# A change to a kernel

A Trainium2 kernel in Tile. Each change is traced through the code before it is run; then its result is given, and at the end why.

## The inputs

The reference program's inputs, by name, type and shape:

~~~text
x: float32 [3125, 256]
src: int32 [53125]
dst: int32 [53125]
edge_weight: float32 [53125]
L0_gnn_W0: float32 [128, 256]
L0_gnn_b0: float32 [128]
L0_gnn_W1: float32 [128, 128]
L0_gnn_b1: float32 [128]
L0_mix_wq: float32 [256, 256]
L0_mix_wk: float32 [256, 256]
L0_mix_wv: float32 [256, 256]
L0_mix_wo: float32 [256, 256]
L0_mix_bo: float32 [256]
L0_mix_ln_k_g: float32 [64]
L0_mix_ln_k_b: float32 [64]
L0_mix_ln_v_g: float32 [64]
L0_mix_ln_v_b: float32 [64]
L0_ffn_gate_w: float32 [256, 8]
L0_ffn_gate_b: float32 [8]
L0_ffn_w1: float32 [8, 256, 1024]
L0_ffn_b1: float32 [8, 1024]
L0_ffn_w2: float32 [8, 1024, 256]
L0_ffn_b2: float32 [8, 256]
~~~

## The kernel

This version passes the check below. Parts that the changes do not touch are left out, as marked.

~~~python
from contextlib import ExitStack
import concourse.bass as bass
import concourse.tile as tile
from concourse import mybir
from concourse.masks import make_identity
from concourse._compat import with_exitstack
FP = mybir.dt.float32
BF = mybir.dt.bfloat16
I32 = mybir.dt.int32
AF = mybir.ActivationFunctionType
ALU = mybir.AluOpType
AX = mybir.AxisListType
PSUM = bass.MemoryType.PSUM
P = 128
N = 3125
D = 256
HD = 128
NE = 53125
NT = 25
NP = NT * P
LAST = N - (NT - 1) * P
SW = 512
STRIPS = [(0, 4), (4, 4), (8, 4), (12, 4), (16, 4), (20, 3), (23, 2)]
EL = 125
EK = NE // EL
EW = 5
NWIN = EK // EW
DUMP = NP * NP
GR = 5
NG = N // GR
GC = 125
NC = NG // GC
SLOT = 128
# ... lines 34 to 39 stand in the diff
BIG = 4
LOW = 208
F = 1024
FC = F // P
XROWS = NEXP * CAP
AHEAD = 10
FILL = 3
EARLY_AT = 3
EARLY = 2
# ... lines 49 to 55 left out
def gps_layer(ctx: ExitStack, tc: tile.TileContext, a: dict, out: bass.AP):
# ... lines 57 to 60 left out
    adj_rows = adj[0 : NP * NP].rearrange("(c r) one -> c (r one)", r=NP)
    const = ctx.enter_context(tc.tile_pool(name="const", bufs=1))
    keep = ctx.enter_context(tc.tile_pool(name="keep", bufs=1))
    small = ctx.enter_context(tc.tile_pool(name="small", bufs=3))
    ps_acc = ctx.enter_context(tc.tile_pool(name="ps_acc", bufs=2, space=PSUM))
    ps_mm = ctx.enter_context(tc.tile_pool(name="ps_mm", bufs=2, space=PSUM))
    def acc(side):
        return ps_acc.tile([P, SW], FP, tag=f"acc{side % 2}", name=f"acc{side % 2}")
    mm_pools = [ps_mm]
    held = {}
    def mm():
        mm_pools.append(mm_pools.pop(0))
        return mm_pools[-1].tile([P, SW], FP, tag="mm", name="mm")
    ident = const.tile([P, P], FP)
# ... lines 75 to 88 stand in the diff
        t = small.tile([P, 4], FP, tag="nt", name="nt")[:, :nt]
        nc.vector.tensor_scalar(v, var, EPS, None, op0=ALU.add)
        nc.vector.tensor_scalar(h, v.bitcast(I32), 1, None, op0=ALU.arith_shift_right)
        nc.vector.tensor_scalar(
            dst.bitcast(I32), h, -1.0, float(0x5F3759DF), op0=ALU.mult, op1=ALU.add
        )
        for _ in range(3):
            nc.vector.scalar_tensor_tensor(t, dst, -0.5, dst, op0=ALU.mult, op1=ALU.mult)
            nc.vector.tensor_tensor(t, t, v, ALU.mult)
            nc.vector.scalar_tensor_tensor(dst, t, 1.5, dst, op0=ALU.add, op1=ALU.mult)
    def transposed(dst, src, nt):
        for d in range(2):
            pt = mm()
            for j in range(nt):
                nc.tensor.transpose(
                    pt[:, j * P : (j + 1) * P], src[:, j, d * P : (d + 1) * P], ident
                )
            nc.scalar.copy(dst[:, d, : nt * P], pt[:, : nt * P])
    def softmax(dst, src, nt, w):
        mx = small.tile([P, 4], FP, tag="mx", name="mx")
        nc.vector.tensor_reduce(mx[:, :nt], src, AX.X, ALU.max)
        nc.vector.tensor_tensor(
            dst, src, mx[:, :nt, None].to_broadcast([P, nt, w]), ALU.subtract
        )
        nc.scalar.activation(dst, dst, AF.Exp)
        sm = small.tile([P, 4], FP, tag="sm", name="sm")
        nc.vector.tensor_reduce(sm[:, :nt], dst, AX.X, ALU.add)
        nc.vector.reciprocal(sm[:, :nt], sm[:, :nt])
        nc.vector.tensor_tensor(
            dst, dst, sm[:, :nt, None].to_broadcast([P, nt, w]), ALU.mult
        )
    def general():
        with ExitStack() as ph:
            build = ph.enter_context(tc.tile_pool(name="g_build", bufs=1))
            wide = ph.enter_context(tc.tile_pool(name="g_wide", bufs=4))
            junk = ph.enter_context(tc.tile_pool(name="g_junk", bufs=2))
            win = ph.enter_context(tc.tile_pool(name="g_win", bufs=4))
            zero = build.tile([P, NP], FP)
            nc.vector.memset(zero, 0.0)
            def key_of(dst, t_src, t_dst):
                ri = build.tile([EL, EK], I32, tag="ri", name="ri")
                ci = build.tile([EL, EK], I32, tag="ci", name="ci")
                nc.sync.dma_start(ri, t_src)
                nc.sync.dma_start(ci, t_dst)
                rf = build.tile([EL, EK], FP, tag="rf", name="rf")
                cf = build.tile([EL, EK], FP, tag="cf", name="cf")
                nc.vector.tensor_copy(rf, ri)
                nc.vector.tensor_copy(cf, ci)
                nc.vector.scalar_tensor_tensor(
                    dst, cf, float(NP), rf, op0=ALU.mult, op1=ALU.add
                )
            key_f = build.tile([EL, EK], FP)
            key_of(key_f, a["src"], a["dst"])
            nc.sync.dma_start(keys.rearrange("(p k) -> p k", k=EK), key_f)
            key_c = build.tile([EL, EK], FP)
            key_of(key_c, a["src_c"], a["dst_c"])
            di = build.tile([EL, EK], I32)
            nc.gpsimd.iota(
                di.rearrange("p (w j) -> p w j", j=EW), pattern=[[0, NWIN], [EL, EW]],
                base=DUMP, channel_multiplier=1,
            )
            to_dump = build.tile([EL, EK], FP)
            nc.vector.tensor_copy(to_dump, di)
            nc.vector.tensor_sub(to_dump, to_dump, key_c)
            ei = build.tile([EL, EW * EL], I32)
            nc.gpsimd.iota(ei, pattern=[[1, EW * EL]], base=0, channel_multiplier=-1)
            later = build.tile([EL, EW * EL], BF)
            nc.vector.tensor_scalar(later, ei, 0.0, None, op0=ALU.is_gt)
            sums = build.tile([EL, EK], FP)
            idx = build.tile([EL, EK], I32)
            for t in range(NT):
                nc.gpsimd.dma_start(adj_rows[t * P : (t + 1) * P, :], zero)
            nc.gpsimd.dma_start(
                adj[NP * NP :].rearrange("(p f) one -> p (f one)", p=P), zero[:, :EW]
            )
            def window(w):
                kb = wide.tile([P, EW * EL], FP, tag="kb", name="kb")
                vb = wide.tile([P, EW * EL], FP, tag="vb", name="vb")
                nc.sync.dma_start(kb, rows_all(keys, w * EW * EL, EW * EL))
                nc.sync.dma_start(vb, rows_all(a["edge_weight"], w * EW * EL, EW * EL))
                seen = win.tile([EL, EW], FP, tag="seen", name="seen")
                for j in range(EW):
                    k = w * EW + j
                    key = key_c[:, k : k + 1]
                    n = (j + 1) * EL
                    jk = junk.tile([EL, EW * EL], FP, tag="jk", name="jk")
                    nc.vector.scalar_tensor_tensor(
                        jk[:, :n], kb[:EL, :n], key, vb[:EL, :n], op0=ALU.is_equal, op1=ALU.mult,
                        accum_out=sums[:, k : k + 1],
                    )
                    n = (EW - j) * EL
                    jb = junk.tile([EL, EW * EL], BF, tag="jb", name="jb")
                    nc.vector.scalar_tensor_tensor(
                        jb[:, :n], kb[:EL, j * EL :], key, later[:, :n], op0=ALU.is_equal,
                        op1=ALU.mult, accum_out=seen[:, j : j + 1],
                    )
                cols = slice(w * EW, (w + 1) * EW)
                nc.vector.scalar_tensor_tensor(
                    seen, seen, 0.0, to_dump[:, cols], op0=ALU.is_gt, op1=ALU.mult
                )
                nc.vector.tensor_add(idx[:, cols], seen, key_c[:, cols])
                for k in range(w * EW, (w + 1) * EW):
# ... lines 191 to 197 left out
                    if k > w * EW:
                        tc.declare_no_dep(
                            sc.ins, group=f"window{w}", reason="cells of a window are distinct"
# ... lines 201 to 205 left out
    def load_part(pool, s, q):
        t0, nt = STRIPS[s]
        c0, w = t0 * P, min(nt * P, N - t0 * P)
        at = pool.tile([P, CH, SW], FP, tag="at", name="at")
        r0, full = q * CH * P, min(CH, (N - q * CH * P) // P)
# ... lines 211 to 214 left out
        if full < CH:
            nc.sync.dma_start(at[:LAST, full, :w], adj_rows[r0 + full * P : N, c0 : c0 + w])
        return at
    def multiply(ps, stationary, s, c, a_rows):
        t0, nt = STRIPS[s]
        w = min(nt * P, N - t0 * P)
        k = P if c < NT - 1 else LAST
        for d in range(len(ps)):
            nc.tensor.matmul(
                ps[d][:, :w], stationary(c, d)[:k], a_rows[:k, :w],
                start=(c == 0), stop=(c == NT - 1),
            )
    def load_constants():
# ... lines 228 to 232 left out
        nc.sync.dma_start(b0, a["b0"].rearrange("(p one) -> p one", one=1))
# ... lines 234 to 242 left out
        for i, name in enumerate(("ln_k_g", "ln_v_g", "ln_k_b", "ln_v_b")):
# ... lines 244 to 256 left out
        tok = const.tile([P, NT], I32)
        nc.gpsimd.iota(tok, pattern=[[P, NT]], base=0, channel_multiplier=1)
        s_idx = const.tile([P, NT], I32)
# ... lines 260 to 263 left out
        key_base = const.tile([1, NEXP], FP)
        nc.vector.tensor_copy(key_base, ki)
        held.update(
            w0T=w0T, w1T=w1T, b0=b0, b1=b1, gate_b=gate_b, gate_c=gate_c, ones=ones, upto=upto,
            rev=rev, qi=qi, run=run, tok=tok, s_idx=s_idx, key_base=key_base, ln=ln,
        )
        def finish():
            pm = mm()
            for d in range(2):
# ... lines 273 to 283 stand in the diff
    def layer(net, runs):
        xa = keep.tile([P, NT, D], FP, tag="xa", name="xa")
# ... lines 286 to 295 stand in the diff
            mv = small.tile([P, 4, 2], FP, tag="mv", name="mv")[:, :nt, :]
            for j in range(nt):
                st = small.tile([P, 6], FP, tag="st", name="st")
                nc.vector.bn_stats(st, xa[:, t0 + j, :])
                nc.vector.bn_aggr(mv[:, j, :], st)
            rs = small.tile([P, 4], FP, tag="rs", name="rs")[:, :nt]
            nc.scalar.activation(rs, mv[:, :, 1], AF.Sqrt, bias=eps_t, scale=1.0)
            mid[s] = mv, rs
        def norm_b(s):
            t0, nt = STRIPS[s]
            mv, rs = mid[s]
            nc.vector.reciprocal(rs, rs)
            nmr = small.tile([P, 4], FP, tag="nmr0", name="nmr0")[:, :nt]
            nc.vector.scalar_tensor_tensor(
                nmr, mv[:, :, 0], -1.0, rs, op0=ALU.mult, op1=ALU.mult
            )
            for j in range(nt):
                nc.scalar.activation(
# ... lines 314 to 345 stand in the diff
            ti = find.tile([P, NG], I32)
            nc.gpsimd.iota(ti, pattern=[[GR, NG]], base=0, channel_multiplier=0)
            gi = find.tile([P, NC], I32)
            nc.gpsimd.iota(gi, pattern=[[GR * GC, NC]], base=0, channel_multiplier=GR)
            si = find.tile([P, P], I32)
            nc.gpsimd.iota(si, pattern=[[1, P]], base=0, channel_multiplier=0)
            thr = find.tile([P, NG], FP)
            nc.vector.tensor_copy(thr, ti)
            g_thr = build.tile([P, NC], FP)
# ... lines 355 to 372 stand in the diff
                nc.tensor.matmul(
                    p[:GC, : EK + 2], part[:, c * GC : (c + 1) * GC], tab, start=True, stop=True
                )
                nc.vector.scalar_tensor_tensor(
                    lt, p[:GC, :EK], g_thr[:GC, one], ones_f[:GC], op0=ALU.is_lt,
                    op1=ALU.mult, accum_out=start[:, one],
                )
                nc.vector.tensor_tensor(start[:, one], start[:, one], p[:GC, EK + 1 :][:, :1], ALU.add)
                nc.vector.tensor_scalar(
                    start_i[:, one], start[:, one], float(NE - SLOT), 0.0, op0=ALU.min, op1=ALU.max
                )
            sources, targets = (
# ... lines 385 to 391 stand in the diff
                ends = prep.tile([GC, 2, SLOT], I32, tag="ends", name="ends")
                for dst, of in (
                    (ends[:, 0, :], sources), (ends[:, 1, :], targets), (q[:, 3, :], weights)
                ):
                    nc.gpsimd.indirect_dma_start(
                        out=dst,
                        out_offset=None,
                        in_=of,
                        in_offset=bass.IndirectOffsetOnAxis(ap=start_i[:, c : c + 1], axis=0),
# ... lines 401 to 407 stand in the diff
                    cut[:, 0, :], ends[:, 0, :], 7, None, op0=ALU.arith_shift_right
                )
# ... lines 410 to 486 stand in the diff
                    p = ps_b.tile([P, SW], FP, tag="b", name="b") if j0 % 8 else acc(1)
                    for j in range(nj):
                        nc.tensor.matmul(
                            p[:GP, j * P : (j + 1) * P], lhs[:, j0 + j], rhs[:, j0 + j],
                            start=True, stop=True,
                        )
                    nc.scalar.copy(
# ... lines 494 to 499 stand in the diff
                nc.sync.dma_start(rows[:112], st[:112, :ng, :])
                nc.sync.dma_start(rows[112:GP], st[112:GP, :ng, :])
            def load_rows(s, c):
                at = first_a.tile([P, SW], FP, tag="a0", name="a0")
                k = P if c < NT - 1 else LAST
# ... lines 505 to 517 stand in the diff
            def take():
                s, c, rows = ready.pop(0)
# ... lines 520 to 540 stand in the diff
                    for _ in range(2):
                        ask()
                while len(ready) > 2 and ready[0][0] == 0:
                    take()
            sums[1] = [acc(1) for _ in range(2)]
            while todo:
                ask()
                take()
            while ready:
                take()
            total = mm()
            nc.tensor.matmul(total[:1, :NC], held["ones"][:GC, 0:1], matched, start=True, stop=True)
            found = build.tile([1, 1], FP)
            nc.vector.tensor_reduce(found, total[:1, :NC], AX.X, ALU.add)
            held["found"] = keep.tile([1, 1], FP, tag="found", name="all_found")
            nc.vector.tensor_scalar(held["found"], found, float(NE), None, op0=ALU.is_equal)
            ph.close()
            return sums
        sums = {}
        if runs:
            with tc.manual_schedule():
# ... lines 562 to 572 stand in the diff
        apool = parts.enter_context(tc.tile_pool(name="apool", bufs=5))
        held_h = parts.enter_context(ExitStack())
        hold = held_h.enter_context(tc.tile_pool(name="hold", bufs=1))
        hT = hold.tile([P, 2, NP], FP)
        nc.vector.memset(hT[:, :, N:], 0.0)
        def to_hT(s, ps):
            t0, nt = STRIPS[s]
            c0, w = t0 * P, min(nt * P, N - t0 * P)
            nc.vector.tensor_copy(hT[:, 0, c0 : c0 + w], ps[0][:, :w])
            nc.scalar.copy(hT[:, 1, c0 : c0 + w], ps[1][:, :w])
        if runs:
            to_hT(0, sums[0])
        w0T, w1T, b0, b1, gate_b, gate_c, ones = (
            held[x] for x in ("w0T", "w1T", "b0", "b1", "gate_b", "gate_c", "ones")
        )
        upto, rev, qi, run, tok, s_idx, key_base = (
            held[x] for x in ("upto", "rev", "qi", "run", "tok", "s_idx", "key_base")
        )
        ln = held["ln"]
        nc.vector.memset(run, 0.0)
        nc.vector.tensor_copy(run[:1, :], qi)
# ... lines 594 to 607 stand in the diff
        nc.vector.memset(kvT, 0.0)
        kvp = att_scope.enter_context(tc.tile_pool(name="kvp", bufs=2, side="right"))
        def spmm(s, stationary, n, between=lambda i: None, ps=None):
            first = AHEAD // CH if ps else 0
            ps = ps or [acc(s) for _ in range(n)]
            for q in range(first, NT // CH):
                at = load_part(apool, s, q)
                for i in range(CH):
                    multiply(ps, stationary, s, q * CH + i, at[:, i, :])
                between(s * (NT // CH) + q)
            return ps
        ps_kv = att_scope.enter_context(tc.tile_pool(name="ps_kv", bufs=1, space=PSUM))
        pk = [ps_kv.tile([P, P], FP, tag=f"kv{hp}", name=f"pk{hp}") for hp in range(2)]
        def kv_tile(t):
            pkv = mm()
            for d in range(2):
                nc.tensor.matmul(
                    pkv, xnT[:, d, t * P : (t + 1) * P], w_kv[:, d, :],
# ... lines 626 to 632 left out
            nc.vector.tensor_tensor(
                kv, p3, mean[:, :, None].to_broadcast([P, 8, 64]), ALU.subtract
# ... lines 635 to 641 left out
            nc.vector.tensor_tensor(kv, kv, rs[:, :, None].to_broadcast([P, 8, 64]), ALU.mult)
            k4 = kv.rearrange("p (i h) d -> p i h d", i=2)
            nc.vector.tensor_tensor(
                k4, k4, ln[:, 0:2, None, :].to_broadcast([P, 2, 4, 64]), ALU.mult
            )
            nc.vector.tensor_tensor(
                k4, k4, ln[:, 2:4, None, :].to_broadcast([P, 2, 4, 64]), ALU.add
            )
            n = P if t < NT - 1 else LAST
            for hp in range(2):
                nc.tensor.matmul(
                    pk[hp], kv[:n, 4 + 2 * hp : 6 + 2 * hp, :], kv[:n, 2 * hp : 2 * hp + 2, :],
                    start=(t == 0), stop=(t == NT - 1),
                )
        def mix_weights():
            for hp in range(2):
                for s in range(2):
                    r = slice(64 * s, 64 * s + 64)
                    nc.vector.tensor_scalar_mul(kvT[r, hp, r], pk[hp][r, r], 1.0 / N)
# ... lines 661 to 672 left out
        def mix_tiles(t0, nt):
            p = mm()
            for j in range(nt):
                for d in range(2):
                    nc.tensor.matmul(
                        p[:, j * D : (j + 1) * D],
                        xnT[:, d, (t0 + j) * P : (t0 + j + 1) * P], w_mix[:, d, :],
                        start=(d == 0), stop=(d == 1),
                    )
            x = xa[:, t0 : t0 + nt, :]
# ... lines 683 to 685 left out
            nc.vector.tensor_tensor(x, x, b_o[:, None, :].to_broadcast([P, nt, D]), ALU.add)
        steps = []
        for t in range(NT):
            steps.append(lambda t=t: kv_tile(t))
        steps += [mix_weights] + [None] * 2
        steps += [lambda t=t: mix_tiles(t, min(2, NT - t)) for t in range(0, NT, 2)]
# ... lines 692 to 694 left out
        for s, (t0, nt) in enumerate(STRIPS):
            c0, w = t0 * P, min(nt * P, N - t0 * P)
            if s or not runs:
                ps = spmm(
                    s, xn_block, 2, lambda i: beside(i - NT // CH - AHEAD // CH), sums.get(s)
# ... lines 700 to 709 left out
            nc.vector.tensor_copy(
                g[:, t0 : t0 + nt, :], pg[:, : nt * HD].rearrange("p (t d) -> p t d", d=HD)
            )
            if s == FILL:
                empty = hold.tile([P, XW], FP)
                nc.vector.tensor_scalar(
                    empty, hT[:, 0, (FILL + 1) * SW - XW : (FILL + 1) * SW], 0.0, 0.0, op0=ALU.is_lt, op1=ALU.mult
# ... lines 717 to 719 left out
                nc.gpsimd.dma_start(
                    xbuf[: n * P, :].rearrange("(p t) d -> p t d", p=P),
                    empty[:, None, :].to_broadcast([P, n, XW]),
                )
                nc.gpsimd.dma_start(xbuf[n * P :, :], empty[: XROWS - n * P, :])
        late = keep.tile([P, NT, D], FP, tag="xn", name="late")
        s0, h_hi = late[:, :, :HD], late[:, :, HD:]
        def padded(p, t0, nt, func, **how):
            w = min(nt * P, N - t0 * P)
# ... lines 729 to 733 left out
        for s, (t0, nt) in enumerate(STRIPS):
            (p,) = spmm(s, lambda c, d: g[:, c, :], 1, lambda i: beside(i + (len(STRIPS) - 1) * NT // CH - AHEAD // CH))
            zT = padded(p, t0, nt, AF.Identity, bias=b0, scale=1.0)
            pz = mm()
            for j in range(nt):
                nc.tensor.transpose(
                    pz[:, j * P : (j + 1) * P], zT[:, j * P : (j + 1) * P], ident
                )
            softmax(
                s0[:, t0 : t0 + nt, :], pz[:, : nt * P].rearrange("p (t d) -> p t d", d=HD), nt, HD
            )
            lo = zpool.tile([P, 4, HD], FP, tag="lo", name="lo")
            for j in range(0, nt, 2):
                m = min(2, nt - j)
                t = t0 + j
                pt = mm()
                for i in range(m):
                    for d in range(2):
                        nc.tensor.transpose(
                            pt[:, i * D + d * P : i * D + (d + 1) * P],
                            hT[:, d, (t + i) * P : (t + i + 1) * P], ident,
                        )
                h3 = pt[:, : m * D].rearrange("p (t d) -> p t d", d=D)
                nc.scalar.copy(h_hi[:, t : t + m, :], h3[:, :, HD:])
# ... lines 758 to 761 left out
            x = xa[:, t0 : t0 + nt, :HD]
            nc.vector.tensor_tensor(x, x, lo[:, :nt, :], ALU.add)
        att_scope.close()
        held_h.close()
        mm_pools.append(net.enter_context(tc.tile_pool(name="ps_m2", bufs=2, space=PSUM)))
        net.callback(mm_pools.remove, mm_pools[-1])
        wts_0 = net.enter_context(tc.tile_pool(name="wts_0", bufs=EARLY, side="right"))
        xe_0 = net.enter_context(tc.tile_pool(name="xe_0", bufs=EARLY, side="right"))
        fin = net.enter_context(tc.tile_pool(name="fin", bufs=4, side="right"))
        hm_0 = net.enter_context(tc.tile_pool(name="hm_0", bufs=EARLY, side="right"))
        xeT_0 = net.enter_context(tc.tile_pool(name="xeT_0", bufs=1, side="right"))
        normed = net.enter_context(tc.tile_pool(name="normed", bufs=2, side="right"))
        masks = net.enter_context(tc.tile_pool(name="masks", bufs=2, side="right"))
        ranked = net.enter_context(tc.tile_pool(name="ranked", bufs=1, side="right"))
# ... lines 776 to 786 left out
        def of_keep(tag):
            flat = keep.tile([P, NT, D], FP, tag=tag, name="w_" + tag).rearrange("p t d -> p (t d)")
# ... lines 789 to 795 left out
        def expert_weights(space, queue, e):
            one = bass.ds(e, 1)
            w1, w2, b1_e, b2_e = space
            queue.dma_start(w1[:, None], f_w1[:, one])
            queue.dma_start(w2[:, None], f_w2[:, one])
            queue.dma_start(b1_e[:, None], f_b1[:, one])
            queue.dma_start(b2_e[:, None], f_b2[one, :].partition_broadcast(P))
            return w1, w2, b1_e, b2_e
        def early_experts():
# ... lines 805 to 807 left out
            nc.vector.scalar_tensor_tensor(
                key, total[:1, :NEXP], 8.0, key_base, op0=ALU.mult, op1=ALU.add
# ... lines 810 to 815 left out
            nc.vector.tensor_scalar(num, num, -1.0, float(NEXP - 1), op0=ALU.mult, op1=ALU.add)
            row = ranked.tile([1, NEXP], I32, name="first_row")
            nc.vector.tensor_scalar(row, num, float(CAP), None, op0=ALU.mult)
# ... lines 819 to 824 left out
            early = []
            for r in range(EARLY):
                e = nc.gpsimd.value_load(num[0:1, r : r + 1], min_val=0, max_val=NEXP - 1)
                early.append(expert_weights(of_pool(wts_0), nc.gpsimd, e))
            gate = ranked.tile([1, NEXP], FP, name="gate_early")
            gate_ins = tc.keep_in_program_order(nc.gpsimd.dma_start(gate, xbuf[0:1, :NEXP]))
            with tc.issue_after(gate_ins.ins):
                for r in range(EARLY):
                    at = nc.gpsimd.value_load(
                        row[0:1, r : r + 1], min_val=0, max_val=(NEXP - 1) * CAP
# ... lines 835 to 839 left out
                    early[r] = early[r], xe, HALF, space_0
            return early, num, row, full, low
# ... lines 842 to 845 left out
        def turned(xe, slots, xeT, early):
            tiles = [(c, min(P, slots - c)) for c in range(0, slots, P)]
            xs = normed.tile([P, 2, D], FP, tag="xs", name="xs")
            for j, (c, n) in enumerate(tiles):
                norm = nc.vector.tensor_scalar(
                    xs[:n, j, :], xe[:n, j, :D], xe[:n, j, D : D + 1], xe[:n, j, D + 1 : D + 2],
                    op0=ALU.mult, op1=ALU.add,
                )
                if early:
                    tc.keep_in_program_order(norm)
            pt = mm()
            for d in range(2):
                for j, (c, n) in enumerate(tiles):
                    nc.tensor.transpose(
                        pt[:, d * HALF + c : d * HALF + c + n],
                        xs[:n, j, d * P : (d + 1) * P], ident[:n, :n],
                    )
            nc.scalar.copy(xeT[:, :, :slots], pt.rearrange("p (d s) -> p d s", d=2)[:, :, :slots])
# ... lines 864 to 874 left out
        def apart(group, ins):
            tc.declare_no_dep(ins.ins, group=group, reason="tokens have rows of their own")
            tc.add_to_no_dep_group(group, ins.ins)
        def outer(hm, xe, w2, b2_e, slots, group):
            for j, c in enumerate(range(0, slots, P)):
                n = min(P, slots - c)
                p = mm()
                for f in range(FC):
# ... lines 883 to 886 left out
                    if f == FC // 2 - 1:
                        yield
# ... lines 889 to 891 left out
                for i in range(3):
                    mk = masks.tile([P, D], I32, tag="mk", name="mk")[:n]
                    if i == 0:
                        nc.vector.tensor_scalar(mk, y, FMAX, None, op0=ALU.is_gt)
# ... lines 896 to 899 left out
                    nc.vector.copy_predicated(y, mk, lim[:n, i : i + 1].to_broadcast([n, D]))
                nc.vector.tensor_tensor(y, y, xe[:n, j, :D], ALU.add)
                sc = nc.gpsimd.indirect_dma_start(
# ... lines 903 to 908 left out
                    bounds_check=N - 1,
# ... lines 910 to 912 left out
                if c + P < slots:
                    yield
        def outer_end(*half):
            for _ in outer(*half):
                pass
        front = []
        def chain(group, halves):
            for (w1, w2, b1_e, b2_e), xe, slots, space in halves:
                xeT, hm = space()
                turned(xe, slots, xeT, group == "early")
                yield
                if front:
                    yield from outer(*front.pop())
                inner(xeT, hm, w1, b1_e, slots)
                front.append((hm, xe, w2, b2_e, slots, group))
                yield
# ... lines 929 to 934 left out
        strip = routing.enter_context(tc.tile_pool(name="strip", bufs=2, side="right"))
        rpool = routing.enter_context(tc.tile_pool(name="rpool", bufs=3, side="right"))
        def tail(s, p):
            t0, nt = STRIPS[s]
            tiles = slice(t0, t0 + nt)
# ... lines 940 to 943 left out
            def wide_(v):
                return v[:, :, None].to_broadcast([P, nt, NEXP])
            stats = small.tile([P, 4, 2, 6], FP, tag="stats", name="stats")
            for j in range(nt):
                nc.vector.bn_stats(stats[:, j, 0, :], xa[:, t0 + j, :HD])
            zT = padded(p, t0, nt, AF.Copy)
# ... lines 950 to 955 left out
            yield
            s1 = strip.tile([P, 4, HD], FP, tag="s1", name="s1")[:, :nt, :]
            nc.vector.tensor_tensor(
                s1, pz[:, : nt * HD].rearrange("p (t d) -> p t d", d=HD),
                b1[:, None, :].to_broadcast([P, nt, HD]), ALU.add,
# ... lines 961 to 971 left out
            tc.keep_in_program_order(nc.scalar.copy(x[:, :, :HD], xa[:, tiles, :HD]))
            nc.gpsimd.tensor_copy(rows[:, :, D + 3].bitcast(I32), tok[:, tiles])
            nc.vector.reciprocal(sm, sm)
            for j in range(nt):
                nc.vector.scalar_tensor_tensor(
                    s1[:, j, :], s1[:, j, :], sm[:, j : j + 1], h_hi[:, t0 + j, :],
                    op0=ALU.mult, op1=ALU.add,
                )
            nc.scalar.activation(s1, s1, AF.Tanh)
            nc.vector.tensor_tensor(x[:, :, HD:], xa[:, tiles, HD:], s1, ALU.add)
            xT = strip.tile([P, 2, SW], FP, tag="xT", name="xT")
            transposed(xT, x, nt)
            yield
# ... lines 985 to 991 left out
            yield
# ... lines 993 to 999 left out
            nc.vector.tensor_tensor(
                logit, pg[:, : nt * NEXP].rearrange("p (t e) -> p t e", e=NEXP), wide_(rs), ALU.mult
            )
            nc.vector.tensor_tensor(
                logit, logit, gate_b[:, None, :].to_broadcast([P, nt, NEXP]), ALU.add
# ... lines 1005 to 1009 left out
            nc.vector.tensor_tensor(oh, oh, rev[:, None, :].to_broadcast([P, nt, NEXP]), ALU.mult)
            first = st1("first")
            nc.vector.tensor_reduce(first, oh, AX.X, ALU.max)
            nc.vector.tensor_tensor(oh, oh, wide_(first), ALU.is_equal)
            pp = mm()[:, : nt * NEXP]
            p3 = pp.rearrange("p (t e) -> p t e", e=NEXP)
            nc.tensor.matmul(
                pp, ones, run[:, None, :].to_broadcast([P, nt, NEXP]), start=True, stop=False
            )
            for j in range(nt - 1):
                nc.tensor.matmul(
                    p3[:, j + 1 :, :], ones,
                    oh[:, j : j + 1, :].to_broadcast([P, nt - 1 - j, NEXP]), start=False, stop=False,
                )
            nc.tensor.matmul(pp, upto, oh, start=False, stop=True)
            yield
            nc.vector.tensor_copy(rows[:, :, D], rs)
            nc.vector.scalar_tensor_tensor(
                rows[:, :, D + 1], mv[:, :, 0], -1.0, rs, op0=ALU.mult, op1=ALU.mult
# ... lines 1029 to 1032 left out
            nc.vector.tensor_scalar(
                end, first, -float(CAP), float((NEXP + 1) * CAP), op0=ALU.mult, op1=ALU.add
            )
            took = st("took")
            nc.vector.tensor_tensor(took, oh, p3, ALU.mult)
            row = st1("row")
            nc.vector.tensor_reduce(row, took, AX.X, ALU.add)
            nc.vector.tensor_tensor(end, row, end, ALU.is_ge)
            nc.vector.scalar_tensor_tensor(
                s_idx[:, tiles], end, float(FAR), row, op0=ALU.mult, op1=ALU.add
# ... lines 1043 to 1048 left out
            for j in range(nt):
                t = t0 + j
                n = P if t < NT - 1 else LAST
# ... lines 1052 to 1060 left out
            full = min(nt, NT - 1 - t0)
            def base(at, src):
                w = tc.keep_in_program_order(nc.sync.dma_start(at, src))
                if s > EARLY_AT:
                    apart("early", w)
            base(
                out[t0 * P : (t0 + full) * P, :].rearrange("(t p) d -> p t d", p=P), x[:, :full, :]
            )
            if full < nt:
                base(out[(t0 + full) * P : N, :], x[:LAST, full, :])
        with tc.manual_schedule(engines={mybir.EngineType.PE}):
            behind = iter(())
            end = len(STRIPS) - 1
            for s in range(len(STRIPS)):
                at = (0, 2, 3, 4) if s < end else (0, 4)
                (p,) = spmm(
                    s, lambda c, d: s0[:, c, :], 1,
                    lambda i: next(behind, None) if i % (NT // CH) in at else None,
                )
                if s < end:
                    for _ in behind:
                        pass
                    behind = tail(s, p)
                if s == EARLY_AT + 1 and runs:
                    early, num, row, full, low = early_experts()
            last = tail(end, p)
            parts.close()
            wts = net.enter_context(tc.tile_pool(name="wts", bufs=2))
# ... lines 1089 to 1094 left out
            if runs:
                fetched = {r: weights(r) for r in (BIG, EARLY)}
# ... lines 1097 to 1105 left out
            else:
                fetched = {}
# ... lines 1108 to 1236 left out
~~~

## The check

Each version is built for the chip and then run in the instruction-level simulator with its race detector on. The run must end, and the outputs must be finite and agree with the reference within bounds. A version can fail by a data race, a semaphore race, a deadlock, NaN or inf, wrong values, a read of memory that it has not written, or a refusal by the build. The simulator fills memory that was never written with NaN and refuses most reads of bytes that still belong to an earlier tile. Tile gives a tile its slot at its first write; tiles of one tag take their slots in the order in which the code first writes them, while other ready work may be reordered; a deadlock over slots is found when the kernel is built.

## Change 1, to the kernel above

~~~diff
--- before.py
+++ after.py
@@ -34,6 +34,8 @@
 CA = NP // P
 GP = GR * CA
 GB = 16
+NORM = 5
+X_PIECES = [(0, 12), (12, NT)]
 NEXP = 8
 CAP = 489
 HALF = 2 * P
@@ -75,14 +77,14 @@
     make_identity(nc, ident)
     eps_t = const.tile([P, 1], FP)
     nc.vector.memset(eps_t, EPS)
-    def load_tiles(dst, src, t0, t1):
+    def load_tiles(queue, dst, src, t0, t1):
         full = min(t1, NT - 1)
         if full > t0:
-            nc.scalar.dma_start(
+            queue.dma_start(
                 dst[:, t0:full, :], src[t0 * P : full * P, :].rearrange("(t p) d -> p t d", p=P)
             )
         if t1 == NT:
-            nc.scalar.dma_start(dst[:LAST, NT - 1, :], src[(NT - 1) * P : N, :])
+            queue.dma_start(dst[:LAST, NT - 1, :], src[(NT - 1) * P : N, :])
     def inv_sqrt(dst, var, nt):
         v = small.tile([P, 4], FP, tag="nv", name="nv")[:, :nt]
         h = small.tile([P, 4], I32, tag="nh", name="nh")[:, :nt]
@@ -273,11 +275,12 @@
                 nc.tensor.matmul(
                     pm[:, :NEXP], ones, gate_w[:, d, :], start=(d == 0), stop=(d == 1)
                 )
+            yield
             nc.vector.scalar_tensor_tensor(
                 gate_c, pm[:, None, :NEXP].to_broadcast([P, 2, NEXP]), -1.0 / D, gate_w,
                 op0=ALU.mult, op1=ALU.add,
             )
-        return finish
+        return finish()
     def network(runs):
         with ExitStack() as net:
             layer(net, runs)
@@ -286,10 +289,10 @@
         xn = keep.tile([P, NT, D], FP, tag="xn", name="xn")
         def xn_block(c, d):
             return xn[:, c, d * P : (d + 1) * P]
-        def load_x():
-            nc.vector.memset(xa[:, NT - 1, :], 0.0)
-            for t0, t1 in ((0, 4), (4, 12), (12, NT)):
-                load_tiles(xa, a["x"], t0, t1)
+        def load_x(queue, t0, t1):
+            if t1 == NT:
+                nc.vector.memset(xa[:, NT - 1, :], 0.0)
+            load_tiles(queue, xa, a["x"], t0, t1)
         mid = {}
         def norm_a(s):
             t0, nt = STRIPS[s]
@@ -314,32 +317,37 @@
                     xn[:, t0 + j, :], xa[:, t0 + j, :], AF.Identity, bias=nmr[:, j : j + 1],
                     scale=rs[:, j : j + 1],
                 )
+        def norm_c(s):
+            t0, nt = STRIPS[s]
             mid[s] = [mm() for d in range(2)]
             for d, pt in enumerate(mid[s]):
                 for j in range(nt):
                     nc.tensor.transpose(
                         pt[:, j * P : (j + 1) * P], xn[:, t0 + j, d * P : (d + 1) * P], ident
                     )
-        def norm_c(s):
+        def norm_d(s):
             t0, nt = STRIPS[s]
             for d, pt in enumerate(mid.pop(s)):
                 nc.scalar.copy(xnT[:, d, t0 * P : (t0 + nt) * P], pt[:, : nt * P])
         att_scope = net.enter_context(ExitStack())
         xt_pool = att_scope.enter_context(tc.tile_pool(name="xt_pool", bufs=1, side="right"))
         xnT = xt_pool.tile([P, 2, NP], FP)
+        w_kv = xt_pool.tile([P, 2, 2 * D], FP)
+        def load_w_kv():
+            nc.gpsimd.dma_start(w_kv, a["wkv"].rearrange("(c p) n -> p c n", p=P))
         def from_runs():
             ph = net.enter_context(ExitStack())
             build = ph.enter_context(tc.tile_pool(name="build", bufs=1))
             prep = ph.enter_context(tc.tile_pool(name="prep", bufs=2))
             ps_b = ph.enter_context(tc.tile_pool(name="ps_b", bufs=2, space=PSUM))
+            seek = ph.enter_context(tc.tile_pool(name="seek", bufs=1))
             early = ExitStack()
             find = early.enter_context(tc.tile_pool(name="find", bufs=1))
             tab_i = find.tile([EL, EK + 1], I32)
-            tab = find.tile([EL, EK + 2], FP)
+            tab = seek.tile([EL, EK + 2], FP)
             nc.vector.memset(tab_i[:, EK:], 1 << 30)
             nc.sync.dma_start(tab_i[:, :EK], a["dst"])
             nc.scalar.dma_start(tab_i[: EL - 1, EK:], a["dst"][1:, 0:1])
-            load_x()
             finish = load_constants()
             fi = find.tile([P, 1], I32)
             nc.gpsimd.iota(fi, pattern=[[0, 1]], base=0, channel_multiplier=EK)
@@ -355,18 +363,23 @@
             nc.vector.tensor_copy(g_thr, gi)
             steps_f = build.tile([P, P], FP)
             nc.vector.tensor_copy(steps_f, si)
-            ones_f = find.tile([P, EK], FP)
+            steps_w = build.tile([P, P, 2], BF)
+            nc.scalar.copy(steps_w, steps_f[:, :, None].to_broadcast([P, P, 2]))
+            ones_f = seek.tile([P, EK], FP)
             nc.vector.memset(ones_f, 1.0)
             nc.vector.tensor_copy(tab[:, EK + 1 :], fi[:EL])
             nc.vector.tensor_copy(tab[:, : EK + 1], tab_i)
-            part = find.tile([EL, NG], FP)
-            nc.vector.tensor_scalar(part, thr[:EL], tab[:, EK : EK + 1], None, op0=ALU.is_le)
-            nc.vector.scalar_tensor_tensor(
-                part, thr[:EL], tab[:, 0:1], part, op0=ALU.is_gt, op1=ALU.mult
-            )
+            part = seek.tile([EL, NG], FP)
+            for g in (slice(0, GC), slice(GC, NG)):
+                nc.vector.tensor_scalar(
+                    part[:, g], thr[:EL, g], tab[:, EK : EK + 1], None, op0=ALU.is_le
+                )
+                nc.vector.scalar_tensor_tensor(
+                    part[:, g], thr[:EL, g], tab[:, 0:1], part[:, g], op0=ALU.is_gt, op1=ALU.mult
+                )
             start = build.tile([GC, NC], FP)
             start_i = build.tile([GC, NC], I32)
-            lt = find.tile([GC, EK], FP)
+            lt = seek.tile([GC, EK], FP)
             def search(c):
                 one = slice(c, c + 1)
                 p = mm()
@@ -385,7 +398,8 @@
                 a[x].rearrange("p (k one) -> (p k) one", one=1) for x in ("src", "dst")
             )
             weights = a["edge_weight"].rearrange("(e one) -> e one", one=1)
-            edge = build.tile([P, 4, NG], FP)
+            edge = build.tile([P, 2, NG], FP)
+            edge_h = build.tile([P, 2, NG + NG % 2], BF)
             matched = build.tile([GC, NC], FP)
             def gather(c):
                 q = prep.tile([GC, 4, SLOT], FP, tag="q", name="q")
@@ -401,7 +415,7 @@
                     )
                 return q, ends
             turned_c = set()
-            def turn(c, q, ends):
+            def turn_ends(c, q, ends):
                 turned_c.add(c)
                 cut = prep.tile([GC, 2, SLOT], I32, tag="cut", name="cut")
                 nc.vector.tensor_scalar(
@@ -410,77 +424,109 @@
                 nc.vector.tensor_scalar(
                     cut[:, 1, :], ends[:, 0, :], 127, None, op0=ALU.bitwise_and
                 )
+                nc.vector.tensor_copy(q[:, 1:3, :], cut)
                 nc.vector.tensor_tensor(
                     q[:, 0, :], ends[:, 1, :], g_thr[:GC, c : c + 1].to_broadcast([GC, SLOT]),
                     ALU.subtract,
                 )
-                nc.vector.tensor_copy(q[:, 1:3, :], cut)
+            def turn_some(c, q, dst, *which):
                 pt = mm()
-                for i in range(4):
+                for i, of in enumerate(which):
                     nc.tensor.transpose(
-                        pt[:, i * GC : (i + 1) * GC], q[:, i, :], ident[:GC, :GC]
+                        pt[:, i * GC : (i + 1) * GC], q[:, of, :], ident[:GC, :GC]
                     )
                 nc.scalar.copy(
-                    edge[:, :, c * GC : (c + 1) * GC],
-                    pt[:, : 4 * GC].rearrange("p (i g) -> p i g", g=GC),
-                )
+                    dst[:, :, c * GC : (c + 1) * GC],
+                    pt[:, : 2 * GC].rearrange("p (i g) -> p i g", g=GC),
+                )
+            def count(c, q):
                 hit = prep.tile([GC, SLOT], FP, tag="hit", name="hit")
                 nc.vector.tensor_scalar(hit, q[:, 0, :], float(GR) - 0.5, None, op0=ALU.is_lt)
                 nc.vector.scalar_tensor_tensor(
                     hit, q[:, 0, :], -0.5, hit, op0=ALU.is_gt, op1=ALU.mult,
                     accum_out=matched[:, c : c + 1],
                 )
+            def turn(c, q, ends):
+                turn_ends(c, q, ends)
+                turn_some(c, q, edge_h, 1, 2)
+                turn_some(c, q, edge, 0, 3)
+                count(c, q)
+            early.close()
             fetched = []
-            for c in range(NC):
+            for c in range(2):
                 search(c)
-                if c < 2:
-                    fetched.append(gather(c))
-                if c == 1:
-                    norm_a(0)
-            early.close()
-            norm_b(0)
-            norm_a(1)
-            norm_c(0)
-            norm_b(1)
-            norm_c(1)
+                fetched.append(gather(c))
+                if c == 0:
+                    load_x(nc.gpsimd, *X_PIECES[0])
+            load_x(nc.gpsimd, *X_PIECES[1])
+            turn_ends(0, *fetched[0])
+            turn_some(0, fetched[0][0], edge_h, 1, 2)
+            turn_some(0, fetched[0][0], edge, 0, 3)
             sel = ph.enter_context(tc.tile_pool(name="sel", bufs=3))
+            spread = ph.enter_context(tc.tile_pool(name="spread", bufs=2))
             pre = ph.enter_context(tc.tile_pool(name="pre", bufs=2))
-            stage = ph.enter_context(tc.tile_pool(name="stage", bufs=2))
-            first_a = ph.enter_context(tc.tile_pool(name="first_a", bufs=6))
+            wide = ph.enter_context(tc.tile_pool(name="wide", bufs=2))
+            stage = ph.enter_context(tc.tile_pool(name="stage", bufs=3))
+            first_a = ph.enter_context(tc.tile_pool(name="first_a", bufs=8))
             ps_0 = [acc(0) for _ in range(2)]
-            some = {}
-            def selections(g0):
-                ng = min(3 * GB, NG - g0)
-                row, blk, _, val = (edge[:, i, g0 : g0 + ng, None] for i in range(4))
+            some, made = {}, {}
+            last = NG // GB
+            def selections(b, nb):
+                g0 = b * GB
+                ng = min(nb * GB, NG - g0)
+                row, val = (edge[:, i, g0 : g0 + ng, None] for i in range(2))
                 in_row = pre.tile([P, 3 * GB, GR], FP, tag="in_row", name="in_row")[:, :ng]
                 nc.vector.tensor_tensor(
                     in_row, steps_f[:, None, :GR].to_broadcast([P, ng, GR]),
                     row.to_broadcast([P, ng, GR]), ALU.is_equal,
                 )
-                in_blk = pre.tile([P, 3 * GB, CA], FP, tag="in_blk", name="in_blk")[:, :ng]
+                in_blk = pre.tile([P, 3 * GB, CA], BF, tag="in_blk", name="in_blk")[:, :ng]
                 nc.vector.tensor_tensor(
                     in_blk, steps_f[:, None, :CA].to_broadcast([P, ng, CA]),
-                    blk.to_broadcast([P, ng, CA]), ALU.is_equal,
+                    edge_h[:, 0, g0 : g0 + ng, None].to_broadcast([P, ng, CA]), ALU.is_equal,
                 )
                 nc.vector.tensor_tensor(in_row, in_row, val.to_broadcast([P, ng, GR]), ALU.mult)
-                return in_row, in_blk
-            def batch(b):
+                for i in range(nb):
+                    one = slice(i * GB, min((i + 1) * GB, ng))
+                    some[b + i] = in_row[:, one], in_blk[:, one]
+            def prepare(b):
                 g0 = b * GB
                 ng = min(GB, NG - g0)
-                if b % 3 == 0:
-                    some[0] = selections(g0)
-                o = b % 3 * GB
-                in_row, in_blk = (x[:, o : o + ng] for x in some[0])
+                cells = wide.tile([P, GB // 2, P, 2], BF, tag="cells", name="cells")
+                m = max(1, ng // 2)
+                k = ng // m
+                nc.vector.tensor_tensor(
+                    cells[:, :m, :, :k], steps_w[:, None, :, :k].to_broadcast([P, m, P, k]),
+                    edge_h[:, 1, g0 : g0 + ng].rearrange("p (i j) -> p i j", j=k)[
+                        :, :, None, :
+                    ].to_broadcast([P, m, P, k]),
+                    ALU.is_equal,
+                )
+                if b not in some:
+                    selections(b, {0: 1, 1: 2}.get(b, 3) if b < last else 1)
+                in_row, in_blk = some.pop(b)
                 lhs = sel.tile([P, GB, GR, CA], FP, tag="lhs", name="lhs")[:, :ng]
                 nc.vector.tensor_tensor(
                     lhs, in_row[:, :, :, None].to_broadcast([P, ng, GR, CA]),
                     in_blk[:, :, None, :].to_broadcast([P, ng, GR, CA]), ALU.mult,
                 )
-                rhs = sel.tile([P, GB, P], FP, tag="rhs", name="rhs")[:, :ng]
-                nc.vector.tensor_tensor(
-                    rhs, steps_f[:, None, :].to_broadcast([P, ng, P]),
-                    edge[:, 2, g0 : g0 + ng, None].to_broadcast([P, ng, P]), ALU.is_equal,
-                )
+                made[b] = lhs, cells
+            def widen(b):
+                lhs, cells = made[b]
+                ng = lhs.shape[1]
+                rhs = spread.tile([P, GB, P], FP, tag="rhs", name="rhs")[:, :ng]
+                if ng == 1:
+                    nc.scalar.copy(rhs[:, 0], cells[:, 0, :, 0])
+                else:
+                    nc.scalar.copy(
+                        rhs.rearrange("p (i j) c -> p i j c", j=2),
+                        cells.rearrange("p i c j -> p i j c"),
+                    )
+                made[b] = lhs, rhs
+            def batch(b):
+                g0 = b * GB
+                ng = min(GB, NG - g0)
+                lhs, rhs = made.pop(b)
                 st = stage.tile([P, GB, P], FP, tag="st", name="st_rows")
                 for j0 in range(0, ng, 4):
                     nj = min(4, ng - j0)
@@ -494,6 +540,8 @@
                         st[:GP, j0 : j0 + nj, :],
                         p[:GP, : nj * P].rearrange("p (g b) -> p g b", b=P),
                     )
+                    if j0 == 0 and b < last:
+                        widen(b + 1)
                 rows = adj[g0 * GP * P : (g0 + ng) * GP * P, :].rearrange(
                     "(g p b) one -> p g (b one)", p=GP, b=P
                 )
@@ -505,13 +553,16 @@
                 c0 = STRIPS[s][0] * P
                 nc.sync.dma_start(at[:k], adj_rows[c * P : c * P + k, c0 : c0 + SW])
                 return at
-            turn(0, *fetched[0])
-            fetched.append(gather(2))
             todo = [(0, c) for c in range(NT)]
             todo[NT - 3 : NT - 3] = [(1, c) for c in range(AHEAD)]
             ready = []
             sums = {0: ps_0}
-            last = NG // GB
+            prepare(0)
+            widen(0)
+            count(0, fetched[0][0])
+            for c in range(2, NC):
+                search(c)
+            fetched.append(gather(2))
             def ask():
                 s, c = todo.pop(0)
                 ready.append((s, c, load_rows(s, c)))
@@ -520,21 +571,26 @@
                 multiply(sums[s], xn_block, s, c, rows)
             for b in range(last + 1):
                 c = (min(NG, (b + 5) * GB) - 1) // GC
-                s = 2 + b // 3
-                more = s < len(STRIPS)
-                if b % 3 == 0 and more:
-                    norm_a(s)
-                if b % 3 == 1 and c not in turned_c:
+                s, step = (b - 1) // NORM, b % NORM
+                if c not in turned_c:
                     turn(c, *fetched[c])
                     if c + 2 < NC:
                         fetched.append(gather(c + 2))
-                if b % 3 == 2 and more:
+                if step == 1 and s < len(STRIPS):
+                    norm_a(s)
+                if step == 3 and s < len(STRIPS):
+                    norm_b(s)
+                if step == 0 and 0 < b and s < len(STRIPS):
                     norm_c(s)
+                if b in (20, 22):
+                    next(finish, None)
+                if b == 24:
+                    load_w_kv()
+                if b < last:
+                    prepare(b + 1)
                 batch(b)
-                if b % 3 == 1 and more:
-                    norm_b(s)
-                if b == 18:
-                    finish()
+                if step == 0 and 0 < b and s < len(STRIPS):
+                    norm_d(s)
                 while todo[0][0] == 0 and (todo[0][1] + 1) * P <= (b - 1) * GB * GR:
                     ask()
                 if todo[0][0] == 1 and b > last - 2:
@@ -562,11 +618,13 @@
                 sums = from_runs()
         else:
             general()
-            load_x()
+            load_w_kv()
+            load_x(nc.scalar, 0, NT)
             for s in range(len(STRIPS)):
                 norm_a(s)
                 norm_b(s)
                 norm_c(s)
+                norm_d(s)
         gnn = net.enter_context(ExitStack())
         zpool = gnn.enter_context(tc.tile_pool(name="zpool", bufs=2))
         parts = gnn.enter_context(ExitStack())
@@ -594,14 +652,12 @@
         g_pool = att_scope.enter_context(tc.tile_pool(name="g_pool", bufs=1, side="right"))
         g = g_pool.tile([P, NT, HD], FP)
         att = att_scope.enter_context(tc.tile_pool(name="att", bufs=1, side="right"))
-        w_kv = att.tile([P, 2, 2 * D], FP)
         w_q = att.tile([P, 2, D], FP)
         w_o = att.tile([P, 2, D], FP)
         b_o = att.tile([P, D], FP)
         kvT = att.tile([P, 2, P], FP)
         kvo = att.tile([P, 2, D], FP)
         w_mix = att.tile([P, 2, D], FP)
-        nc.gpsimd.dma_start(w_kv, a["wkv"].rearrange("(c p) n -> p c n", p=P))
         nc.gpsimd.dma_start(w_q, a["wq"].rearrange("(c p) n -> p c n", p=P))
         nc.gpsimd.dma_start(w_o, a["woT"].rearrange("(c p) n -> p c n", p=P))
         nc.gpsimd.dma_start(b_o, rows_all(a["bo"], 0, D))
~~~

### Trace

1. Hunks in order.
 - Constants `NORM` and `X_PIECES`.
 - `load_tiles` takes a queue.
 - `finish` becomes a generator: it has a `yield` between its matmuls into `pm = mm()` and the read of `pm`.
 - `load_x` is split into pieces.
 - The norm chain becomes four stages: `norm_c` writes two `mm` tiles and `norm_d` reads them.
 - `w_kv` moves to `xt_pool`.
 - `seek` takes `tab`, `ones_f`, `part` and `lt`.
 - `steps_w` is added (bf16, `[P, P, 2]`).
 - `edge` halves and `edge_h` is added (bf16).
 - `turn` splits into `turn_ends`, `turn_some` and `count`.
 - Pools `spread` and `wide` are added; `stage` goes to 3 and `first_a` to 8.
 - `batch` splits into `prepare`, `widen` and `batch`.
 - The main loop is paced by `NORM`.
 - The `general()` branch calls the four stages.

2. Queue and loads. `load_x(nc.gpsimd, *X_PIECES[0])` covers tiles 0 to 11. The second piece covers 12 to 24, and its `t1 == NT` branch first zeroes tile 24 and then loads `dst[:LAST, NT - 1, :]`. Every tile of `xa` is written before `norm_a(0)` at b = 1. These are plain fp32 copies, which GpSimd may issue. Closed.

3. Pool `find` closes before the searches. Does `search` still read something in it? It reads `part`, `tab` and `ones_f` and writes `lt` in `seek`, and it reads `g_thr` and `start` and writes `start_i` in `build`. `thr`, `tab_i` and `fi` have their last printed reads before `early.close()`. Closed by `tab = seek.tile(...)` and its neighbours.

4. Narrow data. `edge_h` holds `q[:, 1]` (block, below 25) and `q[:, 2]` (column, 0 to 127). These integers are exact in bf16, as are the 0/1 results. `turn_some(c, q, edge_h, 1, 2)` puts the block in row 0 and the column in row 1, and the reads use `edge_h[:, 0]` for the block and `edge_h[:, 1]` for `cells`. `edge` gets 0 and 3, read as `row, val`. The mapping agrees.

5. `cells` for ng = 16: m = 8, k = 2, and the `(i j)` split puts group 2i+j at `[i, :, j]`. `widen` rearranges with the same i, j. The last batch is b = 39: `last = 625 // 16 = 39`, ng = 1, m = 1, k = 1, and `widen` copies `cells[:, 0, :, 0]`. Column 625 of `edge_h` is padding and the slice `[g0 : g0 + ng]` stops at 625. Closed.

6. `some`: `selections(0, 1)`, then `selections(1, 2)` for 1 and 2, then threes from 3: 3, 6, ..., 36 covers 36 to 38, and 39 takes one. `prepare(b + 1)` runs for b < 39, so every batch is prepared once. `widen(b + 1)` inside `batch(b)` comes after `prepare(b + 1)`. `sel` has 3 slots for `lhs`; `spread` and `wide` have 2. At most two batches are alive in each. No cycle here.

7. Turn timing. `c = (min(NG, (b + 5) * GB) - 1) // GC` gives c = 1 at b = 3 (127 // 125), c = 2 at b = 11 (255 // 125), c = 3 at b = 19 (383 // 125), c = 4 at b = 27 (511 // 125). `prepare(b + 1)` needs groups up to (b + 2) * 16 at most for one batch and (b + 4) * 16 for three, so the turned columns are there. `fetched[c]` exists: 0 and 1, then 2 from before the loop, then 3 at c = 1 and 4 at c = 2.

8. Norm timing. With `s, step = (b - 1) // NORM, b % NORM`, strip 0 has `norm_a` at b = 1, `norm_b` at 3, `norm_c` and `norm_d` at 5. Strip 3 has 16, 18 and 20; strip 6 has 31, 33 and 35. `take` of chunk 0 needs three ready entries, so chunk 2 must be asked: 384 <= (b - 1) * 80, b = 6, after `norm_b(0)`. Chunk 12 waits for chunk 14: 1920 / 80 = 24, b = 25, after `norm_b(3)` at 18. Closed for `xn`.

9. `mm` slots. `ps_mm` has `bufs=2`, and before `ps_m2` is opened `mm_pools` holds it alone. The tag is `mm`, one bank per tile. PSUM is full here: `ps_acc` has two tags times two, `ps_mm` two, `ps_b` two, eight banks in total, as the Trainium skill's PSUM page gives per partition. So two `mm` tiles can be live at once. At b = 5 `norm_c(0)` takes both, `batch(5)` takes only `ps_b` and `acc(1)`, and `norm_d(0)` then reads both. `turn` falls at 3, 11, 19 and 27, none a multiple of 5. Those trips close.

10. Question: does `finish` meet a held pair? `if b in (20, 22): next(finish, None)`. At b = 20, step = 0 and s = 19 // 5 = 3, which is below 7, so `norm_c(3)` runs just above and executes `mid[s] = [mm() for d in range(2)]`, with transposes writing both tiles. Then `next(finish, None)` runs `pm = mm()` and its matmuls into `pm[:, :NEXP]`. That is a third live tile in two slots.

11. What frees a slot? The first `mid[3]` tile is released after its last accessor, `nc.scalar.copy(xnT[:, d, ...], pt[...])` in `norm_d(3)`. In the code that stands after `batch(b)`. `from_runs` runs under `with tc.manual_schedule():` without an engine list, against the later `engines={mybir.EngineType.PE}`, so all engines keep the written order.
 - TensorE order: transposes of `norm_c(3)`, `pm` matmuls, `batch(20)` matmuls.
 - ScalarE order: copies of `batch(20)` out of `p` into `st`, then the `norm_d(3)` copies.
 - The `pm` matmul waits for the `norm_d(3)` copy; that copy stands behind the `batch(20)` copies; those wait for `batch(20)` matmuls; those stand behind `pm`.

 The cycle is closed. The Trainium skill's TensorE page says matmuls start and complete in program order and only weight loads are pulled ahead, so the chip offers no way around it.

12. Can the old form explain it away? Previously `finish()` ran at b = 18 in one call, after any `norm_c`, when no pair was held (s = 8 there). The split and the new step 0 create the overlap. If instead only the tags' first writes were ordered and the `norm_d` copies could move ahead, the cycle would break; the unprinted body of `manual_schedule` leaves that as the sole escape.

13. Space, roughly: `xa` and `xn` 51,200; `xnT` and `w_kv` 29,696; build about 8,700; prep 9,216; seek about 7,700; sel 24,000; spread 16,384; pre 6,720; wide 8,192; stage 24,576; first_a 16,384; about 202,800 of about 212,800 bytes. Some `const` and `small` lines are left out, so the remaining 10 KB cannot be closed exactly; the visible constants are a few KB. A refusal is possible but not shown.

14. Forecast: the first certain fault is the slot cycle at b = 20, three live `mm` tiles against two slots with the release written after the batch. It would be found when the kernel is built. A space refusal ranks behind it.

Verdict before the run: it deadlocks (chance of passing: 6 in 100).

### Result

The version deadlocked.

~~~text
DeadlockException: Deadlock detected!
Tile mm_1224 (needed by I-1225, InstMatmult from kernel.py::275) is waiting for a slot of tag 'mm' (without tag= or offset=, a tile's tag is its name) of pool 'ps_mm' (bufs=2); all of that tag's slots are held by mm_1214, mm_1215.
If the tiles on a line above must be live at the same time, raise bufs= for their tag or give some of them another tag.
  line 1289, in kernel: with tile.TileContext(nc) as tc:
~~~

## Trying a fix

Steps 10 and 11 found it: mm_1224, needed by I-1225 at kernel.py::275, is pm of finish, and mm_1214 and mm_1215 are the norm_c(3) pair. A repair has to supply a free slot: both finish stages must run between norm_d(3) and norm_c(4), clear of any turn.

~~~diff
--- before.py
+++ after.py
@@ -583,5 +583,5 @@
                 if step == 0 and 0 < b and s < len(STRIPS):
                     norm_c(s)
-                if b in (20, 22):
+                if b in (21, 23):
                     next(finish, None)
                 if b == 24:
~~~

At b = 21 norm_d(3) is already written, so pm can take a slot. It is read at b = 23; norm_c(4) comes at 25, and turns fall at 19 and 27, so no other mm tile is taken meanwhile. No tile or byte is added. The remaining risk is a fault hidden by this deadlock, such as a race. Slot counts of the other printed pools close, so passing is likely. Chance of passing: 85 in 100.

The patched version passed the check.

The patched version passed the build, the simulator and its race detector, though it was not run on a chip. The patch cures the fault: it keeps the split of `finish` and gives up only the two earlier trips. The try's "must run between norm_d(3) and norm_c(4), clear of any turn" is too strict. A gap such as b = 6 to 9 has no held pair and no `turn` either, and a `turn` needs only one slot beside `pm`, because it copies each of its `mm` tiles out before it asks for the next. The other hunks were not tested alone.

## Why change 1 failed

A request for a tile must not be written before the only read that frees a slot for it, when that read itself waits, through the engines' kept order and the data between them, for the first write of the requested tile. Here `batch(20)` makes that link: its matmuls stand behind `pm`, and the `norm_d(3)` copies stand behind its copies. The limit of two comes from `bufs=2` on `ps_mm`. Before change 1, `finish()` ran whole at b = 18, where s = 2 + 18 // 3 = 8 gave no strip, so no pair was held and `pm` was read at once.

On a chip. The build stops while the instructions are being ordered, so no program exists and nothing reaches a chip.

The trace in hindsight. The forecast was right, by the real cause. Steps 9 to 11 decided it, and they hold. Step 12 lists the split beside the new step 0, but the patched version keeps the split: the trip of the first `next(finish, None)` decides.

Step 11 inferred the kept order from `manual_schedule`, whose body is not printed, and step 12 named that as the sole escape; the message shows that no reordering rescued the build. Step 13 rested on left-out `const` and `small` lines. The patched version differs only in the two trip numbers and allocates the same tiles, so the space doubt is settled: they fit.

To carry over. When a helper is split by a `yield` or into stages, so that a tile lives across other work, list for each trip which tiles of its tag are held, whether a new request is written before the read that frees a slot, and whether that read waits for work that stands behind the request. Here that means checking the trip numbers of `finish` against those of `norm_c` and `norm_d`.
